# A change to a kernel

A Trainium2 kernel in raw Bass. Each change is traced through the code before it is run; then its result is given, and at the end why.

## The inputs

From the reference program:

~~~python
kernel_name = 'mk_seq_postln_d2_jaxref_r4_a4c859'
~~~

The reference program's inputs, by name, type and shape:

~~~text
L0_attn_x: float32 [2, 2048, 256]
L0_attn_q_w: float32 [256, 256]
L0_attn_k_w: float32 [256, 256]
L0_attn_v_w: float32 [256, 256]
L0_attn_o_w: float32 [256, 256]
L0_ffn_w_freq_real: float32 [256, 256]
L0_ffn_w_freq_imag: float32 [256, 256]
L0_ffn_bias: float32 [256]
L1_attn_w_qkv: float32 [256, 1536]
L1_attn_b_qkv: float32 [1536]
L1_attn_w_fc: float32 [512, 256]
L1_attn_b_fc: float32 [256]
L1_attn_gamma: float32 [256]
L1_attn_beta: float32 [256]
L1_ffn_centroids: float32 [8, 256]
L1_ffn_ln_g: float32 [8, 256]
L1_ffn_ln_b: float32 [8, 256]
L1_ffn_w1: float32 [8, 256, 1024]
L1_ffn_b1: float32 [8, 1024]
L1_ffn_w2: float32 [8, 1024, 256]
L1_ffn_b2: float32 [8, 256]
~~~

## The kernel

This version passes the check below. Parts that the changes do not touch are left out, as marked.

~~~python
from collections import namedtuple
from contextlib import ExitStack
import numpy as np
import concourse.bass as bass
from concourse import mybir
F32 = mybir.dt.float32
BF16 = mybir.dt.bfloat16
I32 = mybir.dt.int32
ALU = mybir.AluOpType
ACTF = mybir.ActivationFunctionType
X = mybir.AxisListType.X
P = 128
BATCHES, LENGTH, D = 2, 2048, 256
TOKENS = BATCHES * LENGTH
KC = D // P
BLOCKS = TOKENS // P
TILE = 512
BPT = TILE // P
TILES = TOKENS // TILE
HEADS, HD = 16, 16
GH = 4
GROUPS = HEADS // GH
BPB = LENGTH // P
QT = LENGTH // TILE
TPB = TILES // BATCHES
EXTRA = 32
TERMS = [(0, 0), (0, 1), (0, 2), (1, 0), (1, 1), (2, 0)]
MAX_ROWS = (1, 3, 5)
MAXIMA = GH * BPT
H1, DX = 8, 64
PAIRS = H1 * DX // P
EXPERTS, FF = 8, 1024
FC = FF // P
SLOT_TILES = BLOCKS + EXPERTS - 1
ROW = D + 2
# ... lines 36 to 43 stand in the diff
REGION = TOKENS + P
SMALL = 8 + 32 + 64 + 40 + 40 + 8
# ... lines 46 to 51 stand in the diff
AT_P, AT_V = 3 * OPS, 3 * OPS + PRING * 4096
W_BYTES = EXPERTS * KC * FF * 4
# ... lines 54 to 59 stand in the diff
Values = namedtuple("Values", "tile half n bank rested copied")
FoldSpectral = namedtuple("FoldSpectral", "")
# ... lines 62 to 73 stand in the diff
    def __init__(self):
# ... lines 75 to 86 stand in the diff
        self.ring_of[slot] = n
# ... lines 88 to 94 stand in the diff
            self.bank_rested[b] = self.n_split + 1
        else:
            self.bank_copied[b] = self.n_values + 1
        return b, rested, copied
    def project_tile(self, tile):
        self.steps += [TurnX(tile, 0), TurnX(tile, 1)]
        for side in range(2):
            for m in range(KC):
                b, rested, copied = self.bank(True)
                self.steps.append(Project(tile, side, m, self.n_split, b, rested, copied, self.n_split % 4))
                self.n_split += 1
                yield
        for half in range(2):
            b, rested, copied = self.bank(False)
            self.steps.append(Values(tile, half, self.n_values, b, rested, copied))
            self.n_values += 1
            yield
    def max_chunks(self, u):
        self.unit_at = u
# ... lines 114 to 125 stand in the diff
                    yield
            t = self.t_max
            self.t_max += 1
            self.steps.append(Maxima(u, qt, t, n, self.turned_ring.get(t - 2, -1) + 1))
            self.later.append((self.ring_at + TURN_LAG, u, qt, t))
    def send_maxima(self, u, qt, t):
        n, slot, before = self.ring()
        self.turned_ring[t] = n
        self.steps.append(SendMaxima(u, qt, t, n, slot, before))
        self.sent.add((u, qt))
    def all_max_chunks(self):
        for u in range(len(UNITS)):
            yield from self.max_chunks(u)
        while self.later:
            self.send_maxima(*self.later.pop(0)[1:])
    def divide(self, u, qt, t):
        n, slot, before = self.ring()
        self.divided_ring[t] = n
        self.steps.append(Divide(u, qt, t, n, slot, before))
    def run_put_off(self, force=False):
        for entry in list(self.put_off):
            entry[0] -= 1
# ... lines 148 to 168 stand in the diff
    for tile in range(TPB):
# ... lines 170 to 217 stand in the diff
Multiply = namedtuple("Multiply", "n stage g m banks added affine normed")
Begin = namedtuple("Begin", "i stage g eps")
# ... lines 220 to 241 left out
class BackPlan:
    def __init__(self):
        self.steps = []
# ... lines 245 to 255 left out
    def turn(self, stage, g):
        before = {"S": "O", "C": "S", "A": "F"}.get(stage)
        if before and (before, g) not in self.norm_of:
# ... lines 259 to 272 left out
        for half, (b, _, _) in enumerate(uses):
            self.bank_added[b] = 2 * m + half + 1
        normed = self.norm_of["O", g] + 1 if stage == "S" else 0
        self.steps.append(Multiply(self.turn_of[stage, g], stage, g, m, [u[0] for u in uses], [u[1] for u in uses],
                                   [u[2] for u in uses], normed))
# ... lines 278 to 314 left out
        for half in range(2):
# ... lines 316 to 352 left out
def back_plan():
    plan = BackPlan()
    steps = plan.steps
    jobs = [(name[0], int(name[1:])) for name in C_ORDER.split()]
# ... lines 357 to 360 left out
    plan.folds, plan.routes = plan.fold_steps(), plan.route_steps()
    turning = [j for j in jobs if j[0] != "F"]
    plan.turn(*turning.pop(0))
    late = False
    for n, (stage, g) in enumerate(jobs):
        plan.n_job = n
# ... lines 367 to 379 left out
        if not late and BATCHES - 1 in plan.ready:
            steps.append(Experts(False))
            late = True
# ... lines 383 to 385 left out
class Memory:
    def __init__(self, nc, ctx, t, out):
        def sb(name, shape, dt=F32):
            return ctx.enter_context(nc.sbuf_tensor(name, shape, dt))
        self.t = t
        self.big = big = sb("big", [P, BIG // 4])
        def carve(at, shape, dt=F32, parts=P):
            n = int(np.prod(shape)) * (2 if dt == BF16 else 4)
            assert at % 4 == 0 and at + n <= BIG
            v = big[0:parts, at // 4:(at + n) // 4]
            if dt != F32:
                v = v.bitcast(dt)
            if len(shape) > 1:
                names = " ".join(f"a{i}" for i in range(len(shape)))
                v = v.rearrange(f"p ({names}) -> p {names}", **{f"a{i}": s for i, s in enumerate(shape)})
            return v
        self.tok = sb("tok", [P, BLOCKS, ROW])
        self.ident = sb("ident", [P, P])
        self.ident_b = sb("ident_b", [P, P], BF16)
        self.masks = sb("masks", [P, 2, P], BF16)
# ... lines 406 to 409 left out
        self.acc_t = [sb(f"acc_t{i}", [P, TILE]) for i in range(2)]
        self.part_max = [sb(f"part_max{i}", [P, BPT, GH, 4]) for i in range(2)]
        self.neg_max = sb("neg_max", [P, MAXIMA])
        self.max_rest = sb("max_rest", [P, MAXIMA])
        self.max_parts = [sb(f"max_parts{i}", [P, 3, MAXIMA], BF16) for i in range(2)]
        self.max_t = [sb(f"max_t{i}", [3 * MAXIMA, P], BF16) for i in range(2)]
        self.recip_l = sb("recip_l", [P, BPT, GH])
# ... lines 417 to 423 left out
        self.columns = sb("columns", [P, 2 * N_G + N_F])
        self.cent_t = sb("cent_t", [P, KC, EXPERTS])
        self.tile_expert = sb("tile_expert", [1, 40], I32)
        self.position = sb("position", [P, BLOCKS], I32)
# ... lines 428 to 436 stand in the diff
        self.out_rows = out.rearrange("b n d -> (b n) d")
# ... lines 438 to 444 stand in the diff
        self.pad_row = carve(AT_A + 26624, [ROW])
        self.x_t = carve(AT_P, [KC, TOKENS])
        self.folding = {name: carve(AT_SPEC + i * 2048, [KC, D])
                        for i, name in enumerate(("cos", "sin", "nsin", "wr", "wi", "art", "ait"))}
# ... lines 449 to 456 left out
        self.wqk = carve(AT_P, [KC, 2 * H1 * DX])
        self.wfc = carve(AT_P + 8192, [PAIRS, D])
        self.folded_fc = carve(AT_P + 12288, [PAIRS, D])
        self.wv = carve(AT_P + 16384, [KC, H1 * DX])
        self.gram_k_row = carve(AT_P + 20480, [H1 * DX], parts=1)
        self.gram_k = carve(AT_P + 22528, [KC, H1 * DX])
        self.gram = carve(AT_P + 26624, [KC, D + 1])
        self.turned_x = [carve(AT_V + at, [KC, TILE]) for at in (0, 14336)]
# ... lines 465 to 475 left out
        self.before = scratch[:, 320:384].bitcast(BF16)
# ... lines 477 to 480 left out
        self.equal, self.place = ([scratch[:, 112 * w + i * n:112 * w + (i + 1) * n]
                                   .rearrange("p (b e) -> p b e", e=EXPERTS) for w in range(2)] for i in range(2))
# ... lines 483 to 492 left out
        at = AT_V
# ... lines 494 to 511 left out
class Signals:
    def __init__(self, nc, ctx):
        def sem(name):
            return ctx.enter_context(nc.semaphore(name))
# ... lines 516 to 530 left out
        self.v_projected = sem("v_projected")
        self.folded, self.fold_copied = sem("folded"), sem("fold_copied")
# ... lines 533 to 538 stand in the diff
        self.stat, self.moment, self.rooted = sem("stat"), sem("moment"), sem("rooted")
        self.norm_inverse, self.norm_shift, self.normed = sem("norm_inverse"), sem("norm_shift"), sem("normed")
# ... lines 541 to 552 left out
        self.steps, self.hot_set, self.chosen_set = sem("steps"), sem("hot_set"), sem("chosen_set")
        self.counts_taken, self.placed, self.counted = sem("counts_taken"), sem("placed"), sem("counted")
# ... lines 555 to 561 left out
def tensor_front(nc, m, s, plan):
    pe = nc.tensor
    for step in plan.steps:
# ... lines 565 to 578 left out
        elif isinstance(step, Project):
# ... lines 580 to 589 left out
            if step.tile == TPB and step.side == 0:
                pe.wait_ge(s.fold_copied, 3)
# ... lines 592 to 608 left out
        elif isinstance(step, FoldSpectral):
# ... lines 610 to 613 left out
            for terms, b in (((("wr", "cos"), ("wi", "sin")), 2), ((("wi", "cos"), ("wr", "nsin")), 3)):
                for half in range(KC):
                    for i, (l, r) in enumerate(terms):
# ... lines 617 to 620 left out
            pe.wait_ge(s.fold_copied, 2)
            for half in range(KC):
                for i, (l, r) in enumerate((("art", "cos"), ("ait", "nsin"))):
                    for c in range(KC):
                        mm = pe.matmul(m.bank[7][:, half * D:(half + 1) * D], f[l][:, c, half * P:(half + 1) * P],
# ... lines 626 to 652 stand in the diff
            pe.wait_ge(s.xt_by_act, TILES)
            pe.wait_ge(s.xt_by_dve, TILES)
# ... lines 655 to 699 stand in the diff
    loads = [GH + 1 + len(TERMS) * (1 + QT) if i < 3 else 1 + len(TERMS) * (1 + QT) for i in range(u % 3, u + 1, 3)]
    return 16 * sum(loads)
def tensor_back(nc, m, s, plan, front):
    pe = nc.tensor
    b0, b1 = FOLD_BANKS
    for step in plan.steps:
        if isinstance(step, Turn):
            slot = step.n % 2
            if step.n == 0:
                pe.wait_ge(s.ring_taken, front.ring_at)
            if step.normed:
                pe.wait_ge(s.normed, step.normed)
            for c, b in enumerate(TURN_BANKS):
# ... lines 713 to 718 left out
        elif isinstance(step, Multiply):
# ... lines 720 to 724 left out
            elif step.stage == "S":
                pe.wait_ge(s.fold_copied, 5)
# ... lines 727 to 873 left out
        for half in range(2):
# ... lines 875 to 905 left out
def scalar_loads(nc, m, s):
# ... lines 907 to 909 left out
    act.dma_start(m.ident_b[:, :], m.t["c_ident_b"].bitcast(BF16)).then_inc(s.identb_in, 16)
    act.dma_start(m.masks[:, :, :], m.t["c_masks"].bitcast(BF16).rearrange("a p n -> p a n")).then_inc(s.masks_in, 16)
# ... lines 912 to 919 left out
def scalar_front(nc, m, s, plan):
    act = nc.scalar
    for step in plan.steps:
        if isinstance(step, TurnX) and step.half == 0:
            act.wait_ge(s.x_turned, 2 * step.tile + 1)
            act.activation(x_t_view(m, step.tile, 0), turned_view(m, 0), ACTF.Copy).then_inc(s.xt_by_act, 1)
        elif isinstance(step, Project):
            scale = (1.0 / np.sqrt(HD), 1.0)[step.side]
# ... lines 928 to 930 left out
            act.activation(m.parts[step.slot][:, 0, :], m.bank[step.bank], ACTF.Copy,
                           scale=float(scale)).then_inc(s.high, 1)
            act.wait_ge(s.rested, step.n + 1)
            act.activation(m.parts[step.slot][:, 1, :], m.rest[step.slot][:, :], ACTF.Copy).then_inc(s.middle, 1)
        elif isinstance(step, Values):
# ... lines 936 to 938 left out
                act.wait_ge(s.pool_set, 5)
            act.activation(m.v_aug[:, blk:blk + 2, :, 0:HD],
# ... lines 941 to 954 stand in the diff
                   bias=m.eps_col[:, eps:eps + 1]).then_inc(s.rooted, 1)
def scalar_back(nc, m, s, plan):
# ... lines 957 to 959 left out
    for step in plan.steps:
        if isinstance(step, Turn):
            for c, b in enumerate(TURN_BANKS):
# ... lines 963 to 967 left out
                act.activation(m.turned_x[step.n % 2][:, c, :], m.bank[b], ACTF.Copy).then_inc(s.turn_copied, 1)
        elif isinstance(step, Begin):
            root_moments(act, m, s, step.i, BPT, step.eps)
        elif isinstance(step, End):
            j = step.i % 2
            act.wait_ge(s.norm_shift, step.i + 1)
            for r, row in enumerate(m.norm_rows(step.stage, step.g)):
                done = act.activation(row, row, ACTF.Identity, bias=m.shift[:, j, r:r + 1], scale=m.rstd[:, j, r:r + 1])
            done.then_inc(s.normed, 1)
        elif isinstance(step, Affinity):
# ... lines 978 to 980 left out
            act.activation(m.aff_t, m.bank[step.bank][0:EXPERTS, :], ACTF.Copy).then_inc(s.affine_copied, 1)
        elif isinstance(step, TurnValues):
            act.wait_ge(s.wv_turned, step.half + 1)
            act.activation(m.wv_t[:, step.half * 2:step.half * 2 + 2, :].rearrange("p h n -> p (h n)"),
                           m.bank[FOLD_BANKS[step.half]], ACTF.Copy).then_inc(s.wv_copied, 1)
        elif isinstance(step, GramCopy):
            act.wait_ge(s.grammed, step.batch + 1)
            act.activation(m.gram[:, 1, :], m.bank[b1][:, 0:D + 1], ACTF.Copy).then_inc(s.gram_by_act, 1)
# ... lines 989 to 999 left out
def scalar_pads(nc, m, s):
# ... lines 1001 to 1003 left out
    for e in range(1, EXPERTS, 2):
        at = act.value_load(m.pad_at[0:1, e:e + 1], min_val=e * REGION, max_val=e * REGION + TOKENS)
        act.dma_start(m.routed_dram[bass.ds(at, P), :], m.pad_tile[:, :]).then_inc(s.pads_out[1], 16)
# ... lines 1007 to 1015 left out
def scalar_experts(nc, m, s, plan):
# ... lines 1017 to 1019 left out
    def gates(tiles):
        for i in tiles:
            k = i % ROWS_AHEAD
            act.wait_ge(s.rows_in[k], 16 * (i // ROWS_AHEAD + 1))
            act.activation(m.gate[:, k:k + 1], m.xs[k][:, D:D + 1], ACTF.Exp, scale=-1.0).then_inc(s.gate_exp, 1)
# ... lines 1025 to 1048 left out
def vector_front(nc, m, s, plan):
    dve = nc.vector
    dve.memset(m.ones[:, :], 1.0).then_inc(s.vector_set, 1)
    for i, eps in enumerate((1e-5, 1e-6, 1e-5 / 4)):
        dve.memset(m.eps_col[:, i:i + 1], eps).then_inc(s.vector_set, 1)
    for step in plan.steps:
# ... lines 1055 to 1057 left out
        elif isinstance(step, Project):
            scale = (1.0 / np.sqrt(HD), 1.0)[step.side]
# ... lines 1060 to 1062 left out
        elif isinstance(step, FoldSpectral):
            for i, (name, b) in enumerate((("art", 2), ("ait", 3))):
                dve.wait_ge(s.folded, i + 1)
                dve.tensor_scalar(m.folding[name][:, :, :].rearrange("p c n -> p (c n)"), m.bank[b], 1.0 / D, None,
                                  ALU.mult).then_inc(s.fold_copied, 1)
            dve.wait_ge(s.folded, 3)
            dve.tensor_copy(m.spectral[:, :, :].rearrange("p c n -> p (c n)"), m.bank[7]).then_inc(s.fold_copied, 1)
            dve.wait_ge(s.fold_copied, 3)
            for c in range(KC):
# ... lines 1072 to 1082 stand in the diff
                dve.wait_ge(s.max_split, 4 * step.t)
            dve.tensor_reduce(m.neg_max[:, :].rearrange("p (h r) -> p r h", h=GH),
                              m.part_max[step.t % 2][:, :, :, 0:step.qt + 1], X, ALU.max,
                              negate=True).then_inc(s.negated, 1)
            dve.wait_ge(s.negated, step.t + 1)
        elif isinstance(step, SendMaxima):
            dve.wait_ge(s.ring_filled, step.ring + 1)
# ... lines 1090 to 1103 stand in the diff
            dve.reciprocal(m.recip_l[:, :, :], view[:, :, :, HD]).then_inc(s.inverted, 1)
            dve.wait_ge(s.inverted, step.t + 1)
            dve.tensor_tensor(dst, view[:, :, :, 0:HD], m.recip_l[:, :, :].unsqueeze(3)
                              .broadcast_to([P, BPT, GH, HD]), ALU.mult).then_inc(s.ring_taken, 1)
def take_moments(dve, m, s, i, rows):
    j = i % 2
    for r, row in enumerate(rows):
# ... lines 1111 to 1127 left out
def vector_back(nc, m, s, plan):
# ... lines 1129 to 1138 left out
    dve.wait_ge(s.sums_taken, len(UNITS) * QT)
    dve.memset(m.chosen[0], 0.0).then_inc(s.chosen_set, 1)
    dve.wait_ge(s.chosen_set, 1)
    for step in plan.steps:
# ... lines 1143 to 1177 left out
        elif isinstance(step, Parameters):
            o = 2 * N_G + N_F
            dve.wait_ge(s.params_turned, 1)
            dve.tensor_copy(m.columns[:, :], m.bank[b0][:, 0:o]).then_inc(s.params_set, 2)
# ... lines 1182 to 1198 left out
        elif isinstance(step, HeadSoftmax):
            dve.wait_ge(s.head_scored, step.batch + 1)
            for rows in halves:
                dve.tensor_reduce(m.head_stat[rows, 0, :], head_blocks(rows)[0], X, ALU.max).then_inc(s.head_max, 1)
# ... lines 1203 to 1207 left out
        elif isinstance(step, HeadTurn):
            dve.wait_ge(s.head_exped, 2 * (step.batch + 1))
            for rows in halves:
                dve.tensor_reduce(m.head_stat[rows, 1, :], head_blocks(rows)[1], X, ALU.add).then_inc(s.head_total, 1)
# ... lines 1212 to 1257 left out
        elif isinstance(step, PlaceRows):
# ... lines 1259 to 1261 left out
            dve.tensor_tensor(m.place[w], counts, wide(region, wide_group, 1), ALU.add).then_inc(s.counts_taken, 1)
# ... lines 1263 to 1265 left out
            dve.tensor_copy(m.position[:, g * BPT:(g + 1) * BPT], m.row[w]).then_inc(s.placed, 1)
            dve.wait_ge(s.placed, g + 1)
# ... lines 1268 to 1281 left out
    over, weighed = m.final_f
# ... lines 1283 to 1369 left out
def pool_front(nc, m, s, plan):
    pool = nc.gpsimd
    pool.memset(m.pad_row[:, 0:D + 1], 0.0).then_inc(s.pool_set, 1)
    pool.memset(m.pad_row[:, D + 1:ROW].bitcast(I32), NO_TOKEN).then_inc(s.pool_set, 1)
# ... lines 1374 to 1379 stand in the diff
            pool.tensor_tensor(m.parts[step.slot][:, 2, :], m.rest[step.slot][:, :], m.parts[step.slot][:, 1, :],
                               ALU.subtract).then_inc(s.low, 1)
        elif isinstance(step, Maxima):
# ... lines 1383 to 1388 left out
            pool.tensor_tensor(m.max_rest[:, :], m.neg_max[:, :], parts[:, 0, :], ALU.subtract).then_inc(s.max_split, 1)
            pool.wait_ge(s.max_split, 4 * t + 2)
# ... lines 1391 to 1396 stand in the diff
    pool.memset(m.ones_b, 1.0).then_inc(s.onesb_set, 1)
    for step in plan.steps:
# ... lines 1399 to 1410 left out
        elif isinstance(step, PlaceRows):
            g = step.g
            pool.wait_ge(s.placed, g + 1)
            pool.wait_ge(s.normed, step.normed)
            for blk in range(g * BPT, (g + 1) * BPT):
                pool.indirect_dma_start(m.routed_dram, bass.IndirectOffsetOnAxis(ap=m.position[:, blk:blk + 1], axis=0),
# ... lines 1417 to 1426 left out
def sync_front(nc, m, s, plan):
# ... lines 1428 to 1433 left out
    for step in plan.steps:
# ... lines 1435 to 1443 left out
        elif isinstance(step, SendMaxima):
            sp.wait_ge(s.ring_taken, step.ring + 1)
            for a, row in enumerate(MAX_ROWS):
                sp.dma_start(m.q_op[step.u % 3][row:row + 1, step.qt, :, :].rearrange("o h n -> o (h n)"),
                             m.max_t[step.t % 2][a * MAXIMA:(a + 1) * MAXIMA, :]).then_inc(s.max_rows[step.t % 2], 16)
        elif isinstance(step, Residuals):
            sp.wait_ge(s.ring_taken, step.ring)
# ... lines 1451 to 1457 left out
def load_operands(sp, m, s, step):
    u, slot = step.u, step.u % 3
# ... lines 1460 to 1464 left out
    if u < 3:
        if u == 1:
            sp.wait_ge(s.fold_copied, 5)
# ... lines 1468 to 1472 left out
        for h in range(GH):
            sp.dma_start(m.k_op[slot][0:EXTRA, h, :], m.t["c_key_rows"].bitcast(BF16)).then_inc(s.op_in[slot], 16)
    else:
        sp.wait_ge(s.scored, operands_free(u))
    sp.dma_start(m.q_op[slot][0:EXTRA, :, :, :],
                 m.t["c_query_rows"].bitcast(BF16)[:, g, :, :, :]).then_inc(s.op_in[slot], 16)
    for i, (q_part, k_part) in enumerate(TERMS):
        rows = slice(EXTRA + i * HD, EXTRA + (i + 1) * HD)
        q_src, k_src = (m.split_dram[side, part, g * GH * HD:(g + 1) * GH * HD, b * LENGTH:(b + 1) * LENGTH]
                        .rearrange("(h r) n -> r h n", h=GH) for side, part in ((0, q_part), (1, k_part)))
        sp.dma_start(m.k_op[slot][rows, :, :], k_src).then_inc(s.op_in[slot], 16)
        for qt in range(QT):
# ... lines 1485 to 1491 stand in the diff
    sp.wait_ge(s.sums_taken, len(UNITS) * QT)
    sp.wait_ge(s.ring_taken, plan.front_ring)
# ... lines 1494 to 1509 left out
    sp.dma_start(m.before, t["c_before"].bitcast(BF16)).then_inc(s.channel_in, 16)
    sp.dma_start(m.small[:, :], t["c_small"]).then_inc(s.channel_in, 16)
    w2_view = t["L1_ffn_w2"].rearrange("e (c p) n -> p e c n", p=P)
    for step in plan.steps:
# ... lines 1514 to 1534 left out
    for e in range(0, EXPERTS, 2):
        at = sp.value_load(m.pad_at[0:1, e:e + 1], min_val=e * REGION, max_val=e * REGION + TOKENS)
        sp.dma_start(m.routed_dram[bass.ds(at, P), :], m.pad_tile[:, :]).then_inc(s.pads_out[0], 16)
def sync_experts(nc, m, s):
    sp = nc.sync
    def fetch(i):
        k = i % ROWS_AHEAD
        at = sp.value_load(m.tile_row[0:1, i:i + 1], min_val=0, max_val=EXPERTS * REGION)
        if i >= ROWS_AHEAD:
            sp.wait_ge(s.out_done[i % 2], 16 * ((i - ROWS_AHEAD) // 2 + 1))
        sp.dma_start(m.xs[k], m.routed_dram[bass.ds(at, P), :]).then_inc(s.rows_in[k], 16)
# ... lines 1546 to 1604 left out
def bf16_bits(a):
    return (np.ascontiguousarray(a, np.float32).view(np.uint32) >> 16).astype(np.uint16)
def bf16_parts(a):
    out = []
    for _ in range(3):
        part = (np.asarray(a, np.float32).view(np.uint32) & np.uint32(0xFFFF0000)).view(np.float32)
        out.append(part)
        a = (np.asarray(a, np.float32) - part).astype(np.float32)
    return out
def constants():
    i = np.arange(P)
    slopes = np.array([(2.0 ** (-8.0 / HEADS)) ** (h + 1) for h in range(HEADS)], np.float32)
    position = np.arange(LENGTH)
    key_rows = np.zeros((EXTRA, LENGTH), np.float32)
    query_rows = np.zeros((EXTRA, HEADS, LENGTH), np.float32)
    for n, part in enumerate(bf16_parts(slopes)):
        key_rows[2 * n] = position // P * P
        query_rows[2 * n] = part[:, None]
        key_rows[2 * n + 1] = 1.0
        key_rows[6 + n] = position % P
        query_rows[6 + n] = part[:, None]
    angle = 2 * np.pi * (np.outer(np.arange(D), np.arange(D)) % D) / D
    small = np.zeros((P, SMALL), np.float32)
    small[:, 0:8] = 8 - np.arange(8)
    small[:, 8:40] = P * np.arange(32)
    small[:, 40:104] = (np.arange(8)[None, :] < np.arange(8)[:, None]).reshape(-1)
    small[:, 104:144] = np.arange(40)
    small[:, 144:184] = P * np.arange(40)
    small[:, 184:192] = REGION * np.arange(8)
    return {
        "c_ident": np.eye(P, dtype=np.float32),
        "c_ident_b": bf16_bits(np.eye(P)),
        "c_masks": bf16_bits(np.stack([np.where(i[:, None] > i[None, :], MASKED, 0.0),
                                       np.where(i[None, :] > i[:, None], MASKED, 0.0)])),
        "c_key_rows": bf16_bits(key_rows), "c_query_rows": bf16_bits(query_rows.reshape(EXTRA, GROUPS, GH, QT, TILE).transpose(0, 1, 3, 2, 4)),
        "c_cos": np.cos(angle).astype(np.float32), "c_sin": np.sin(angle).astype(np.float32),
        "c_nsin": (-np.sin(angle)).astype(np.float32),
# ... lines 1642 to 1656 left out
~~~

## The check

Each version is built for the chip and then run in the instruction-level simulator with its race detector on. The run must end, and the outputs must be finite and agree with the reference within bounds. A version can fail by a data race, a semaphore race, a deadlock, NaN or inf, wrong values, a read of memory that it has not written, or a refusal by the build. The simulator fills memory that was never written with NaN and refuses most reads of bytes that still belong to an earlier tile.

## Change 1, to the kernel above

~~~diff
--- before.py
+++ after.py
@@ -36,8 +36,9 @@
 MASKED = -1e30
 N_G, N_F = EXPERTS * KC, EXPERTS * FC
 UNITS = [(b, g) for b in range(BATCHES) for g in range(GROUPS)]
-TURN_LAG = 6
-PULL_A, PULL_B = 3, 1.75
+TURN_LAG = 3
+PULL_A = 1536
+WEIGH_LAG, WEIGH_COST = 5300, 2560
 C_ORDER = "O0 O1 O2 O3 S0 S1 O4 S2 S3 O5 O6 S4 O7 S5 S6 S7"
 GRAM_STEP, FOLD_LAG, ROUTE_LAG = 2, 3, 1
 NO_TOKEN = 1 << 20
@@ -46,6 +47,7 @@
 ROWS_AHEAD, W1_AHEAD = 6, 3
 OPS = 2 * GH * LENGTH * 2
 PRING = 2 * GH
+PLACES = 4
 VBYTES = BLOCKS * HEADS * (HD + 1) * 4
 BIG = 3 * OPS + PRING * 4096 + VBYTES
 AT_A, AT_SPEC = 2 * OPS, OPS
@@ -54,6 +56,7 @@
 AT_X = AT_P - W_BYTES // EXPERTS
 EARLY = (AT_X - W_BYTES) * EXPERTS // W_BYTES
 PROJECT_BANKS = (2, 3, 7)
+SCORE_BANKS, LATE_SCORE_BANKS, SUMS_BANK, MAX_BANKS = (0, 1, 2), (6, 7), 3, ((4, 5), (6, 7))
 TURN_BANKS, PRODUCT_BANKS, ROUTE_BANK, FOLD_BANKS = (0, 1), (2, 3, 4), 5, (6, 7)
 TurnX = namedtuple("TurnX", "tile half")
 Project = namedtuple("Project", "tile side m n bank rested copied slot")
@@ -62,12 +65,13 @@
 Operands = namedtuple("Operands", "u scored")
 PadRow = namedtuple("PadRow", "")
 ClearSums = namedtuple("ClearSums", "")
-Chunk = namedtuple("Chunk", "u qt r heads c width ring slot before")
+Chunk = namedtuple("Chunk", "u qt r heads c width per_bank ring slot before")
 Maxima = namedtuple("Maxima", "u qt t ring turned_before")
 SendMaxima = namedtuple("SendMaxima", "u qt t ring slot before")
-Score = namedtuple("Score", "u qt pieces h n pair before ring_clear first p job")
-Weigh = namedtuple("Weigh", "u qt t pieces piece job first last")
-TakeSums = namedtuple("TakeSums", "t job divided_before")
+Score = namedtuple("Score", "u qt kb q0 heads n bank before ring_clear first place at")
+Select = namedtuple("Select", "place at scored n")
+Weigh = namedtuple("Weigh", "u qt t blocks scored selected first last n")
+TakeSums = namedtuple("TakeSums", "t weighed divided_before")
 Divide = namedtuple("Divide", "u qt t ring slot before")
 Residuals = namedtuple("Residuals", "ring")
 class FrontPlan:
@@ -75,12 +79,17 @@
         self.steps = []
         self.n_bank = self.n_split = self.n_values = 0
         self.bank_rested, self.bank_copied = {}, {}
-        self.ring_slots, self.ring_at, self.ring_of = [0, 1, 2], 0, {}
+        self.ring_slots, self.ring_at, self.ring_of = [0, 1], 0, {}
         self.later, self.put_off = [], []
         self.t_max = 0
         self.turned_ring, self.divided_ring = {}, {}
         self.unit_at = 0
         self.sent = set()
+        self.clock, self.owed = 0, 0
+        self.n_score = self.n_select = self.n_weigh = self.n_place = 0
+        self.place_job = {}
+        self.score_banks, self.bank_at, self.ring_clear = list(SCORE_BANKS), {}, 0
+        self.waiting = []
     def ring(self):
         n, slot = self.ring_at, self.ring_slots[self.ring_at % len(self.ring_slots)]
         before = self.ring_of.get(slot, -1) + 1
@@ -88,7 +97,7 @@
         self.ring_at += 1
         return n, slot, before
     def bank(self, rests):
-        b = PROJECT_BANKS[self.n_bank % 3]
+        b = PROJECT_BANKS[self.n_bank % (2 if self.ring_at else 3)]
         self.n_bank += 1
         rested, copied = self.bank_rested.pop(b, 0), self.bank_copied.pop(b, 0)
         if rests:
@@ -114,12 +123,16 @@
         for qt in range(QT):
             for r in range(BPT):
                 left = (r + 1) * P
-                per = TILE // left if TILE // left in (1, 2, 4) else 1
-                pieces = [((h,), c, TILE) for h in range(GH) for c in range(qt)]
-                pieces += [(tuple(range(h, h + per)), qt, left) for h in range(0, GH, per)]
-                for heads, c, width in pieces:
+                pieces = [((h, h + 1), c, TILE, 1) for c in range(qt) for h in (0, 2)]
+                if left < TILE // 2 + 1:
+                    pieces.append((tuple(range(GH)), qt, left, (4, 2)[r]))
+                else:
+                    pieces += [((h, h + 1), qt, left, 1) for h in (0, 2)]
+                for heads, c, width, per_bank in pieces:
                     n, slot, before = self.ring()
-                    self.steps.append(Chunk(u, qt, r, heads, c, width, n, slot, before))
+                    self.steps.append(Chunk(u, qt, r, heads, c, width, per_bank, n, slot, before))
+                    self.owed -= len(heads) * width
+                    self.clock += len(heads) * width
                     for entry in [e for e in self.later if e[0] <= self.ring_at]:
                         self.later.remove(entry)
                         self.send_maxima(*entry[1:])
@@ -148,21 +161,48 @@
             if force or entry[0] <= 0:
                 self.put_off.remove(entry)
                 self.divide(*entry[1:])
-    def weigh(self, u, qt, t, pieces, job, first, last):
-        for piece in range(2):
-            self.steps.append(Weigh(u, qt, t, pieces, piece, job, first, last))
-            if piece == 1 and last:
-                self.steps.append(TakeSums(t, job, self.divided_ring.get(t - 2, -1) + 1))
-                self.put_off.append([3, u, qt, t])
-            yield
+    def max_work(self, ahead, columns, last_unit):
+        self.owed += columns
+        while self.owed > 0 and self.unit_at <= last_unit:
+            if next(ahead, StopIteration) is StopIteration:
+                break
+        self.owed = min(self.owed, TILE)
+    def score(self, u, qt, block, heads, first, place):
+        kb, q0, at = block
+        bank = self.score_banks[self.n_score % len(self.score_banks)]
+        clear = self.ring_clear if bank in LATE_SCORE_BANKS else 0
+        self.steps.append(Score(u, qt, kb, q0, heads, self.n_score, bank, self.bank_at.get(bank, -1) + 1, clear, first,
+                                place, at))
+        self.bank_at[bank] = self.n_score
+        self.n_score += 1
+        self.clock += len(heads) * (TILE - q0)
+    def select(self, place, at):
+        self.steps.append(Select(place, at, self.n_score, self.n_select))
+        self.n_select += 1
+    def next_place(self, job):
+        place = self.n_place % PLACES
+        self.n_place += 1
+        self.weigh_ready(self.place_job.get(place, -1))
+        self.place_job[place] = job
+        return place
+    def weigh(self, u, qt, t, blocks, scored, selected, first, last):
+        self.steps.append(Weigh(u, qt, t, blocks, scored, selected, first, last, self.n_weigh))
+        self.n_weigh += 1
+        self.clock += WEIGH_COST * len(blocks)
+        if last:
+            self.steps.append(TakeSums(t, self.n_weigh, self.divided_ring.get(t - 2, -1) + 1))
+            self.put_off.append([5, u, qt, t])
+    def weigh_ready(self, until=None):
+        while self.waiting and (self.waiting[0][0] <= self.clock or (until is not None and self.waiting[0][1] <= until)):
+            self.weigh(*self.waiting.pop(0)[2])
 def take(source, n):
     for _ in range(n):
         if next(source, StopIteration) is StopIteration:
             return
-def pairs_of(qt):
-    out = [[(2 * i, 0, 0), (2 * i + 1, 0, TILE)] for i in range(2 * qt)]
+def blocks_of(qt):
     k = qt * BPT
-    return out + [[(k, 0, 0), (k + 1, P, TILE)], [(k + 2, 2 * P, 2 * P), (k + 3, 3 * P, TILE)]]
+    out = [[(2 * i, 0, 0), (2 * i + 1, 0, 0)] for i in range(2 * qt)]
+    return out + [[(k, 0, 0), (k + 1, P, 0)], [(k + 2, 2 * P, 0), (k + 3, 3 * P, 2 * P)]]
 def front_plan():
     plan = FrontPlan()
     steps = plan.steps
@@ -170,48 +210,46 @@
         take(plan.project_tile(tile), 6)
     steps += [Operands(0, 0), FoldSpectral(), Operands(1, 0)]
     ahead = plan.all_max_chunks()
+    take(ahead, 1)
     for tile in range(TPB, TILES):
         for _ in plan.project_tile(tile):
-            take(ahead, PULL_A)
+            plan.max_work(ahead, PULL_A, 0)
     steps += [PadRow(), Operands(2, 0), ClearSums()]
-    waiting, pairs_used, pair_at = None, [0, 1], {}
-    owed, n, job = 0.0, 0, 0
-    ring_clear = 0
+    job = 0
     for u in range(len(UNITS)):
         for qt in range(QT):
             t = u * QT + qt
             while (u, qt) not in plan.sent:
                 take(ahead, 1)
-            if (len(UNITS) - 1, QT - 1) in plan.sent and len(pairs_used) == 2:
-                pairs_used.append(2)
-                plan.ring_slots = [2]
-                ring_clear = max(plan.ring_of[0], plan.ring_of[1]) + 1
-            pairs = pairs_of(qt)
-            for i, pieces in enumerate(pairs):
-                work = plan.weigh(*waiting) if waiting else iter(())
-                for h in range(GH):
-                    pair = pairs_used[n % len(pairs_used)]
-                    clear = ring_clear if pair == 2 else 0
-                    steps.append(Score(u, qt, pieces, h, n, pair, pair_at.get(pair, -1) + 1, clear,
-                                       i == 0 and h == 0, n % PRING, job))
-                    pair_at[pair] = n
-                    n += 1
-                    owed += PULL_B
-                    while owed >= 1:
-                        if plan.unit_at <= u + 1:
-                            take(ahead, 1)
-                        owed -= 1
-                    plan.run_put_off()
-                    if h % 2:
-                        take(work, 1)
-                take(work, 10)
-                waiting = (u, qt, t, pieces, job, i == 0, i == len(pairs) - 1)
+            if (len(UNITS) - 1, QT - 1) in plan.sent and len(plan.score_banks) == 3:
+                plan.score_banks += LATE_SCORE_BANKS
+                plan.ring_slots = [0]
+                plan.ring_clear = plan.ring_of[1] + 1
+            jobs = blocks_of(qt)
+            for i, blocks in enumerate(jobs):
+                narrow, diagonal = i == len(jobs) - 1, i >= len(jobs) - 2
+                placed = []
+                for n, block in enumerate(blocks):
+                    heads = [(h,) for h in range(GH)] if not narrow else [(0, 1), (2, 3)] if n == 0 else [(0, 1, 2, 3)]
+                    if not (narrow and n):
+                        place = plan.next_place(job)
+                    placed.append(block + (place,))
+                    for k, hs in enumerate(heads):
+                        plan.score(u, qt, block, hs, i == 0 and n == 0 and k == 0, place)
+                        plan.max_work(ahead, len(hs) * (TILE - block[1]), u + 1)
+                        plan.run_put_off()
+                        plan.weigh_ready()
+                    if diagonal:
+                        plan.select(place, block[2])
+                selected = plan.n_select if diagonal else 0
+                plan.waiting.append((plan.clock + WEIGH_LAG, job, (u, qt, t, placed, plan.n_score, selected, i == 0,
+                                                                   i == len(jobs) - 1)))
                 job += 1
         if u + 3 < len(UNITS):
-            steps.append(Operands(u + 3, n))
+            steps.append(Operands(u + 3, plan.n_score))
         if u == GROUPS + 1:
             steps.append(Residuals(plan.divided_ring[GROUPS * QT - 1] + 1))
-    take(plan.weigh(*waiting), 10)
+    plan.weigh_ready(job)
     plan.run_put_off(True)
     return plan
 Turn = namedtuple("Turn", "n stage g normed multiplied routed")
@@ -428,9 +466,10 @@
         self.tile_row = sb("tile_row", [1, 40], I32)
         self.pad_at = sb("pad_at", [1, EXPERTS], I32)
         self.head_stat = sb("head_stat", [P, 3, PAIRS])
-        self.pair = [ctx.enter_context(nc.psum_tensor(f"pair{i}", [P, 2 * TILE], F32)) for i in range(3)]
-        single = [ctx.enter_context(nc.psum_tensor(f"single{i}", [P, TILE], F32)) for i in range(2)]
-        self.bank = [half for p in self.pair for half in (p[:, 0:TILE], p[:, TILE:])] + [s[:, :] for s in single]
+        self.pair = [ctx.enter_context(nc.psum_tensor(f"pair{i}", [P, 2 * TILE], F32)) for i in range(4)]
+        self.bank = [half for p in self.pair for half in (p[:, 0:TILE], p[:, TILE:])]
+        self.max_tile = [self.pair[banks[0] // 2] for banks in MAX_BANKS]
+        self.sums = self.bank[SUMS_BANK]
         self.split_dram = nc.dram_tensor("split_dram", [2, 3, D, TOKENS], BF16).ap()
         self.routed_dram = nc.dram_tensor("routed_dram", [EXPERTS * REGION + P, ROW], F32).ap()
         self.x_view = t["L0_attn_x"].rearrange("b (n p) d -> p (b n) d", p=P)
@@ -438,7 +477,7 @@
         self.v_aug = carve(AT_V, [BLOCKS, HEADS, HD + 1])
         self.q_op = [carve(s * OPS, [QT, GH, TILE], BF16) for s in range(3)]
         self.k_op = [carve(s * OPS + OPS // 2, [GH, LENGTH], BF16) for s in range(3)]
-        self.p_ring = [carve(AT_P + i * 4096, [1024]) for i in range(PRING)]
+        self.p_ring = carve(AT_P, [PLACES, GH, TILE])
         self.w_qkv0 = [carve(AT_A + i * 2048, [KC, D]) for i in range(3)]
         self.parts = [carve(AT_A + 6144 + i * 3072, [3, TILE], BF16) for i in range(4)]
         self.rest = [carve(AT_A + 18432 + i * 2048, [TILE]) for i in range(4)]
@@ -533,6 +572,7 @@
         self.ring_filled, self.ring_taken = sem("ring_filled"), sem("ring_taken")
         self.negated, self.max_split = sem("negated"), sem("max_split")
         self.scored, self.exped, self.weighed = sem("scored"), sem("exped"), sem("weighed")
+        self.selected = sem("selected")
         self.sums_cleared, self.sums_taken, self.inverted = sem("sums_cleared"), sem("sums_taken"), sem("inverted")
         self.turned, self.turn_copied, self.turn_used = sem("turned"), sem("turn_copied"), sem("turn_used")
         self.product, self.added = sem("product"), sem("added")
@@ -626,27 +666,31 @@
                                        f[r][:, c, :], start=(i == 0 and c == 0), stop=(i == 1 and c == KC - 1))
             mm.then_inc(s.folded, 1)
         elif isinstance(step, Chunk):
-            slot, b = step.u % 3, 4 + step.slot
+            slot = step.u % 3
             if step.qt == 0 and step.r == 0 and step.heads[0] == 0:
                 pe.wait_ge(s.op_in[slot], operand_bytes(step.u))
             if step.ring == 0:
                 pe.wait_ge(s.masks_in, 16)
                 pe.wait_ge(s.identb_in, 16)
+            if step.ring == 1:
+                pe.wait_ge(s.fold_copied, 3)
             if step.before:
                 pe.wait_ge(s.ring_taken, step.before)
             w = step.width
             for n, h in enumerate(step.heads):
-                mm = pe.matmul(m.bank[b][:, n * w:(n + 1) * w], m.q_op[slot][:, step.qt, h, step.r * P:(step.r + 1) * P],
+                bank = m.bank[MAX_BANKS[step.slot][n // step.per_bank]]
+                o = n % step.per_bank * w
+                mm = pe.matmul(bank[:, o:o + w], m.q_op[slot][:, step.qt, h, step.r * P:(step.r + 1) * P],
                                m.k_op[slot][:, h, step.c * TILE:step.c * TILE + w], start=True, stop=True)
                 if step.c == step.qt:
-                    mm = pe.matmul(m.bank[b][:, (n + 1) * w - P:(n + 1) * w], m.ident_b[:, :], m.masks[:, 1, :],
+                    mm = pe.matmul(bank[:, o + w - P:o + w], m.ident_b[:, :], m.masks[:, 1, :],
                                    start=False, stop=True, skip_group_check=True)
             mm.then_inc(s.ring_filled, 1)
         elif isinstance(step, SendMaxima):
             pe.wait_ge(s.max_split, 4 * (step.t + 1))
             if step.before:
                 pe.wait_ge(s.ring_taken, step.before)
-            pe.transpose(m.bank[4 + step.slot].bitcast(BF16)[0:3 * MAXIMA, 0:P],
+            pe.transpose(m.bank[MAX_BANKS[step.slot][0]].bitcast(BF16)[0:3 * MAXIMA, 0:P],
                          m.max_parts[step.t % 2][:, :, :].rearrange("p a n -> p (a n)"),
                          m.ident_b[:, :]).then_inc(s.ring_filled, 1)
         elif isinstance(step, ClearSums):
@@ -655,45 +699,40 @@
             pe.wait_ge(s.rested, TILES * 2 * KC)
             pe.wait_ge(s.v_copied, TILES * 2)
         elif isinstance(step, Score):
-            slot, t = step.u % 3, step.u * QT + step.qt
+            slot, t, w = step.u % 3, step.u * QT + step.qt, TILE - step.q0
             if step.first:
                 pe.wait_ge(s.max_rows[t % 2], 48 * (t // 2 + 1))
             if step.ring_clear:
                 pe.wait_ge(s.ring_taken, step.ring_clear)
             if step.before:
                 pe.wait_ge(s.exped, step.before)
-            out = m.pair[step.pair]
-            for kb, q0, at in step.pieces:
-                mm = pe.matmul(out[:, at:at + TILE - q0], m.k_op[slot][:, step.h, kb * P:(kb + 1) * P],
-                               m.q_op[slot][:, step.qt, step.h, q0:TILE], start=True, stop=True)
-                if kb >= step.qt * BPT:
-                    mm = pe.matmul(out[:, at:at + P], m.ident_b[:, :], m.masks[:, 0, :],
-                                   start=False, stop=True, skip_group_check=True)
+            for n, h in enumerate(step.heads):
+                mm = pe.matmul(m.bank[step.bank][:, n * w:(n + 1) * w], m.k_op[slot][:, h, step.kb * P:(step.kb + 1) * P],
+                               m.q_op[slot][:, step.qt, h, step.q0:TILE], start=True, stop=True)
             mm.then_inc(s.scored, 1)
         elif isinstance(step, Weigh):
             b, g = UNITS[step.u]
-            kb, q0, at = step.pieces[step.piece]
-            if step.first and step.piece == 0:
+            if step.first:
                 if step.t:
                     pe.wait_ge(s.sums_taken, step.t)
                 else:
                     pe.wait_ge(s.sums_cleared, 1)
-            if step.piece == 0:
-                pe.wait_ge(s.exped, GH * (step.job + 1))
-            for h in range(GH):
-                tile = m.p_ring[(step.job * GH + h) % PRING]
-                mm = pe.matmul(m.bank[7][32 * h:32 * h + HD + 1, q0:TILE], m.v_aug[:, b * BPB + kb, g * GH + h, :],
-                               tile[:, at:at + TILE - q0], start=(step.first and step.piece == 0),
-                               stop=(step.last and step.piece == 1), skip_group_check=True)
-            if step.piece == 1:
-                mm.then_inc(s.weighed, 1)
+            pe.wait_ge(s.exped, step.scored)
+            if step.selected:
+                pe.wait_ge(s.selected, step.selected)
+            for n, (kb, q0, at, place) in enumerate(step.blocks):
+                for h in range(GH):
+                    mm = pe.matmul(m.sums[32 * h:32 * h + HD + 1, q0:TILE], m.v_aug[:, b * BPB + kb, g * GH + h, :],
+                                   m.p_ring[:, place, h, at:at + TILE - q0], start=(step.first and n == 0),
+                                   stop=(step.last and n == 1), skip_group_check=True)
+            mm.then_inc(s.weighed, 1)
         elif isinstance(step, Divide):
             a = step.t % 2
             pe.wait_ge(s.sums_taken, step.t + 1)
             if step.before:
                 pe.wait_ge(s.ring_taken, step.before)
             for r in range(BPT):
-                mm = pe.transpose(m.bank[4 + step.slot][:, r * P:(r + 1) * P], m.acc_t[a][:, r * P:(r + 1) * P],
+                mm = pe.transpose(m.bank[MAX_BANKS[step.slot][0]][:, r * P:(r + 1) * P], m.acc_t[a][:, r * P:(r + 1) * P],
                                   m.ident[:, :])
             mm.then_inc(s.ring_filled, 1)
 def operand_bytes(u):
@@ -941,14 +980,16 @@
                            m.bank[step.bank].rearrange("p (j h d) -> p j h d", j=2, h=HEADS),
                            ACTF.Copy).then_inc(s.v_copied, 1)
         elif isinstance(step, Score):
-            lo, hi = step.pieces[0][2], step.pieces[1][2] + TILE - step.pieces[1][1]
+            w = TILE - step.q0
             act.wait_ge(s.scored, step.n + 1)
-            act.activation(m.p_ring[step.p][:, lo:hi], m.pair[step.pair][:, lo:hi], ACTF.Exp).then_inc(s.exped, 1)
+            act.activation(m.p_ring[:, step.place, step.heads[0]:step.heads[-1] + 1, step.at:step.at + w],
+                           m.bank[step.bank][:, 0:len(step.heads) * w].rearrange("p (h n) -> p h n", n=w),
+                           ACTF.Exp).then_inc(s.exped, 1)
         elif isinstance(step, TakeSums):
-            act.wait_ge(s.weighed, step.job + 1)
+            act.wait_ge(s.weighed, step.weighed)
             if step.t >= 2:
                 act.wait_ge(s.ring_filled, step.divided_before)
-            act.activation(m.acc_t[step.t % 2][:, :], m.bank[7], ACTF.Copy).then_inc(s.sums_taken, 1)
+            act.activation(m.acc_t[step.t % 2][:, :], m.sums, ACTF.Copy).then_inc(s.sums_taken, 1)
 def root_moments(act, m, s, i, rows, eps):
     act.wait_ge(s.moment, i + 1)
     act.activation(m.std[:, i % 2, 0:rows], m.moments[:, i % 2, 0:rows, 1], ACTF.Sqrt,
@@ -1072,11 +1113,13 @@
                 part = m.spectral[:, c, c * P:(c + 1) * P]
                 dve.tensor_tensor(part, part, m.ident[:, :], ALU.add).then_inc(s.fold_copied, 1)
         elif isinstance(step, Chunk):
-            b, n = 4 + step.slot, len(step.heads)
+            n, w = len(step.heads), step.width
+            banks = m.max_tile[step.slot][:, 0:n // step.per_bank * TILE].rearrange("p (b n) -> p b n", n=TILE)
+            if step.per_bank > 1:
+                banks = m.max_tile[step.slot][:, 0:n * w].rearrange("p (h n) -> p h n", n=w)
             dve.wait_ge(s.ring_filled, step.ring + 1)
             dve.tensor_reduce(m.part_max[(step.u * QT + step.qt) % 2][:, step.r, step.heads[0]:step.heads[0] + n, step.c],
-                              m.bank[b][:, 0:n * step.width].rearrange("p (h n) -> p h n", n=step.width), X,
-                              ALU.max).then_inc(s.ring_taken, 1)
+                              banks[:, :, 0:w], X, ALU.max).then_inc(s.ring_taken, 1)
         elif isinstance(step, Maxima):
             dve.wait_ge(s.ring_taken, step.ring + 1)
             if step.t:
@@ -1090,14 +1133,14 @@
             if step.t >= 2:
                 dve.wait_ge(s.max_rows[step.t % 2], 48 * (step.t // 2))
             dve.tensor_copy(m.max_t[step.t % 2][:, :],
-                            m.bank[4 + step.slot].bitcast(BF16)[0:3 * MAXIMA, 0:P]).then_inc(s.ring_taken, 1)
+                            m.bank[MAX_BANKS[step.slot][0]].bitcast(BF16)[0:3 * MAXIMA, 0:P]).then_inc(s.ring_taken, 1)
         elif isinstance(step, ClearSums):
             dve.wait_ge(s.v_copied, TILES * 2)
             dve.wait_ge(s.rested, TILES * 2 * KC)
-            dve.memset(m.bank[7], 0.0).then_inc(s.sums_cleared, 1)
+            dve.memset(m.sums, 0.0).then_inc(s.sums_cleared, 1)
         elif isinstance(step, Divide):
             b, g = UNITS[step.u]
-            view = m.bank[4 + step.slot].rearrange("p (r h n) -> p r h n", r=BPT, h=GH)
+            view = m.bank[MAX_BANKS[step.slot][0]].rearrange("p (r h n) -> p r h n", r=BPT, h=GH)
             blk = b * BPB + step.qt * BPT
             dst = m.tok[:, blk:blk + BPT, g * GH * HD:(g + 1) * GH * HD].rearrange("p r (h n) -> p r h n", h=GH)
             dve.wait_ge(s.ring_filled, step.ring + 1)
@@ -1374,6 +1417,7 @@
     pool.iota(m.tok[:, :, D + 1].bitcast(I32), pattern=[[P, BLOCKS]], base=0, channel_multiplier=1).then_inc(s.pool_set, 1)
     pool.memset(m.tok[:, :, D:D + 1], 1.0).then_inc(s.pool_set, 1)
     pool.memset(m.v_aug[:, :, :, :], 1.0).then_inc(s.pool_set, 1)
+    zero = pool.to_reg(0.0)
     for step in plan.steps:
         if isinstance(step, Project):
             pool.wait_ge(s.middle, step.n + 1)
@@ -1391,6 +1435,11 @@
             pool.tensor_copy(parts[:, 1, :], m.max_rest[:, :]).then_inc(s.max_split, 1)
             pool.wait_ge(s.max_split, 4 * t + 3)
             pool.tensor_tensor(parts[:, 2, :], m.max_rest[:, :], parts[:, 1, :], ALU.subtract).then_inc(s.max_split, 1)
+        elif isinstance(step, Select):
+            weights = m.p_ring[:, step.place, :, step.at:step.at + P]
+            pool.wait_ge(s.exped, step.scored)
+            pool.affine_select(weights, weights, pattern=[[0, GH], [1, P]], compare_op=ALU.is_ge, fill=zero, base=0,
+                               channel_multiplier=-1).then_inc(s.selected, 1)
 def pool_back(nc, m, s, plan):
     pool = nc.gpsimd
     pool.wait_ge(s.sums_taken, len(UNITS) * QT)
@@ -1485,7 +1534,7 @@
             sp.dma_start(m.q_op[slot][rows, qt, :, :],
                          q_src[:, :, qt * TILE:(qt + 1) * TILE]).then_inc(s.op_in[slot], 16)
 def operands_free(u):
-    return (u - 2) * GH * sum(len(pairs_of(qt)) for qt in range(QT))
+    return (u - 2) * sum(2 * qt * 2 * GH + 2 * GH + 3 for qt in range(QT))
 def sync_back(nc, m, s, plan):
     sp = nc.sync
     t = m.t
~~~

### Trace

1. Hunks in order.
   - Constants: `TURN_LAG` 3, `PULL_A` 1536, `PLACES` 4, new bank tuples.
   - Tuples `Chunk`, `Score`, `Weigh`, `TakeSums` are reshaped; `Select` is new.
   - `FrontPlan`: ring slots [0, 1], project banks 2 and 3 once the ring starts, chunks of two or four heads, and new methods `max_work`, `score`, `select`, `next_place`, `weigh_ready`.
   - `blocks_of` and `front_plan`: one key block per place, with the last two blocks of a tile sharing one.
   - Memory: four PSUM pairs, `max_tile`, `sums` = bank 3, `p_ring` as [4, 4, 512]. Semaphore `selected` is new.
   - PE: `Chunk` spreads over two banks; `Score` loses its mask matmul; `Weigh` waits on `exped` and `selected`.
   - ACT: `Exp` from one bank into a place. DVE: reduces over `max_tile`, clears `sums`. Pool: `affine_select` per diagonal block. `operands_free` gets a new count.

2. Space. Four pairs of 1024 fp32 make 16 KiB, exactly the eight PSUM banks. `p_ring` is 4·4·512·4 = 32768 bytes, equal to the old `PRING * 4096`. Nothing grows.

3. Does the ring meet projection or folding in bank 7? Ring 0 takes slot 0, banks 4 and 5. Ring 1 takes banks 6 and 7, and PE first waits `s.fold_copied` at 3, after DVE's copy `m.bank[7]` into `spectral`. From tile 4 on, `self.n_bank % (2 if self.ring_at else 3)` gives 2, 3, 2, ... because `take(ahead, 1)` has made `ring_at` 1. The kept `wait_ge(s.fold_copied, 3)` at tile `TPB` frees banks 2 and 3 of the fold. The waits in front of the fold's own bank 7 write are left out of the print and are not changed.

4. Chunk geometry. At r=0 four heads of 128 fill bank 4. At r=1 `per_bank` is 2, so heads 0 and 1 sit at 0 and 256 of bank 4 and heads 2 and 3 in bank 5; the DVE view `0:n*w` = 0:1024 has the same order. At r=2 width 384 puts one head per bank, and `banks[:, :, 0:w]` skips columns 384 to 511, which this chunk does not write. At r=3 width is 512. Each mask matmul directly follows its own head's `start=True`, so a later head's start in the same bank cannot disturb a sum still needed. All columns c in 0..qt of `part_max` are filled.

5. Do score banks 0, 1, 2 and sums bank 3 start clean? PE's `ClearSums` waits `xt_by_act`, `xt_by_dve`, `rested` and `v_copied` in full. DVE's memset has the last two, and the first `Weigh` waits `sums_cleared`. Score n=3 returns to bank 0 with `before` = 1, waiting for exp 0. When banks 6 and 7 join, `ring_clear` = `ring_of[1] + 1` waits for DVE's last use of slot 1, and later ring uses stay in slot 0. A Divide or SendMaxima in slot 0 carries its own `before`.

6. Place reuse: can ACT overwrite weights that PE still reads? Job 0 uses places 0 and 1, narrow job 1 uses place 2, the next takes 3 and then 0. `next_place` calls `weigh_ready(place_job[0])`, so job 0's Weigh precedes the new Score in PE's queue. The Trainium skill states that matmuls complete in program order, so `scored` at n+1 shows those reads finished before ACT writes. In the narrow job the block at q0=256 fills 0:256 of each head and the block at q0=384 fills 256:384; their selects touch 0:128 and 256:384. These are disjoint from the concurrent exp of the other block.

7. Select and Weigh. Pool waits `exped` at the score count including this block's four heads or groups; `selected` is incremented per select. Job 0 ends with `selected` = 2, the narrow job with 4, and Weigh waits those values. The kept condition is j - p >= 0, key p not after query j, the complement of `masks[0]`. Wide diagonal block k+1 has q0=128 and its own place, so its triangle also lies at 0:128.

8. Sums and divides. `start` is on the first block of a tile, which has q0=0, once per 32-partition quadrant. `TakeSums` waits the running `n_weigh`. Four places hold at most a few blocks, and the tile between t-2 and t takes at least three places and 11 scores, more than the five of `put_off`; so `divided_ring[t-2]` exists. The final `weigh_ready(job)` empties the list. Every wait of Pool's new steps, and every wait on them, names a step earlier in the plan, and all engines walk the same list, so no cycle is formed by Pool's new steps.

9. `operands_free`: non-diagonal jobs number 2·qt with 8 scores each, 16·qt; the diagonal pair gives 8 + 3. The formula gives 16·qt + 11, which agrees. For u=3 it is 140, unit 0's total (11+27+43+59). `max_work` can step one chunk into unit u+2, whose operands were requested after unit u-1.

10. What value reaches ACT where the mask matmul was removed? Old PE code added -1e30 for keys after the query, so `Exp` gave 0. Now `Exp` takes `m.bank[step.bank]` unmasked, and only afterwards does Pool write 0. The maximum sent to row 1, 3, 5 still comes from `Chunk`, which adds `m.masks[:, 1, :]` for c == qt. It is therefore a maximum over causal keys only and does not bound the later keys.

11. How large is that exponent? `slopes` for h=0 is 2^-0.5 = 0.7071. `key_rows` give `position // P * P` plus `position % P`, each times the slope. At batch start, query 0 has only key 0 allowed, so its maximum is s(0,0). For key 127 the exponent is 0.7071·127 + s(0,127) - s(0,0) = 89.80 plus the content difference. fp32 overflows above about 88.72, so inf arises when that difference exceeds -1.08. Pairs (0,126) and (1,127) stand at 89.10 and need more than -0.38. Pairs such as (0,125) stand at 88.39 and need only +0.33.

12. Can the content terms keep all of them low? There are 32 diagonal blocks, each with several such pairs in head 0. Small content scores leave (0,127) near 89.8, over the limit; wide content scores make some difference positive. In later blocks the maximum may exceed the query's own score, but earlier keys lose 0.707 per position, so that relief is limited. An inf in `p_ring` is close to certain, with no clamp in the `Exp` line. The skill page on ScalarE gives no saturation to a finite value for exp.

13. Does the select remove it in time? If it is a plain selection, `fill=zero` replaces inf before `Weigh` reads, since `selected` orders them, and the output would be finite. The inf has nevertheless been written by ACT and read by Pool. The check counts inf on the way as a failure, and a select formed with products would give NaN. How the simulator treats that intermediate is not printed, and this is the remaining doubt.

14. Weighing. Banks, places, counts and semaphore order all close. The one finding is the unmasked `Exp` on diagonal blocks of head 0, whose exponent reaches 89.8 over a limit of 88.7, met in the first unit. The forecast is inf on the way; the alternative is a pass because Pool overwrites it.

Verdict before the run: it produces NaN or inf (chance of passing: 42 in 100).

### Result

The version produced NaN or inf.

~~~text
NonfiniteError: dt.float32@pair0_set:[[1024, 128], [1, 512]]_acted has 4 nonfinite elements, 0.006103515625%
~~~

## Trying a fix

Steps 10 to 12 found it: `pair0`, 128 partitions by 512 columns, fits Score 0, whose unmasked `Exp` gave the 4 nonfinite elements, 0.0061% of 65536. The repair must lower every exponent before `Exp`; a constant carried inside the maximum cancels in the division and keeps `Select`.

~~~diff
--- before.py
+++ after.py
@@ -1673,4 +1673,5 @@
         key_rows[6 + n] = position % P
         query_rows[6 + n] = part[:, None]
+    query_rows[1] = 32.0
     angle = 2 * np.pi * (np.outer(np.arange(D), np.arange(D)) % D) / D
     small = np.zeros((P, SMALL), np.float32)
~~~

`Chunk` sees row 1 as 32 times key 1.0, so the maximum grows by 32; `SendMaxima` then overwrites that row, and scores fall by 32. The exponent 89.8 becomes 57.8, leaving about 31 for content. Causal weights peak near e^-32 and the division cancels it; underflow touches only terms about e^-55 of the peak. No count or space changes. A later fault in the new place or bank order could still show. Chance of passing: 84 in 100.

The patched version passed the check.

The patched version passes, so every activation output was finite in the check's inputs; it was not run on a chip. The patch cures the fault, keeps `Select` and leaves the mask matmul out. "The repair must lower every exponent" is too strong: only the non-causal pairs overflowed, so lowering those alone would do. The patch gives up 32 of the exponent's range at the low end, and its safety rests on content differences below about 31.

## Why change 1 failed

The rule comes from the message: a nonfinite activation result stops the run, before the select of that block can replace it. Before the change, the matmul of `m.masks[:, 0, :]` in `Score` put -1e30 on later keys ahead of `Exp`, so these weights came out as 0.

On a chip the harm is unclear: a plain select would replace the value, but no run shows exp's large-input result or the select's arithmetic.

The trace in hindsight. Steps 10 and 11 decided it, and they hold: the margins -1.08, -0.38 and +0.33 recount. The result settles step 13's doubt: the check stops at the activation output, so the later select does not save the version. It also bears out step 12, which rested partly on a guess about the size of the content scores. The last sentence of step 12 proves nothing for a chip: the Trainium skill's page "ScalarE: Activation LUTs" lists a clamp of out-of-range inputs among the steps before the lookup, so a finite result is not excluded there. The pass of the patched version supports the place, bank and semaphore counts of steps 5 to 9 for this plan. Whether the select itself copes with inf stays open, not run. Step 3 rested in part on left-out fold waits.

To carry over. When a mask before an exponential is replaced by a select after it, compute the largest exponent of the masked pairs, positional bias included, against the fp32 limit, if the maximum subtracted covers only the allowed pairs.
